# A change to a kernel

A Trainium2 kernel in Tile for eight cores. Each change is traced through the code before it is run; then its result is given, and at the end why.

## The kernel

This version passes the check below.

~~~python
import contextlib
import ml_dtypes
import numpy as np
import concourse.bass as bass
import concourse.tile as tile
from concourse import mybir
from concourse.kernels.custom_comms.operand import DstId, remote_transfer
from concourse.libnrt import (
    TRN2_NUM_CORES_PER_NODE,
    PhysicalAddress,
    get_dma_mask_from_physical,
    logical_to_physical_core_id,
)
F32 = mybir.dt.float32
BF = mybir.dt.bfloat16
AF = mybir.ActivationFunctionType
ALU = mybir.AluOpType
AX = mybir.AxisListType
NT = 1601
NB = 13
REM = NT - 12 * 128
LN2 = float(np.log(2.0))
GROUP = [list(range(8))]
def input_shard_spec():
    return {
        "x": (("core_a", "core_b"), None, None),
        "ctx_1024": (("core_a", "core_b"), None, None),
        "L0_attn_Wz_f": (None, "hbm"),
        "L0_attn_Wh_f": (None, "hbm"),
        "L0_attn_Wz_b": (None, "hbm"),
        "L0_attn_Wh_b": (None, "hbm"),
        "L0_attn_bz_f": ("hbm",),
        "L0_attn_bh_f": ("hbm",),
        "L0_attn_bz_b": ("hbm",),
        "L0_attn_bh_b": ("hbm",),
    }
def _consts():
    eye = np.eye(128, dtype=np.float32)
    bones = np.zeros((128, 4), np.float32)
    for g in range(4):
        bones[g * 32 : (g + 1) * 32, g] = 1.0
    cb = np.concatenate([eye, bones], axis=1)
    p = np.arange(128)
    fold = (p[:, None] % 64 == p[None, :] % 64).astype(np.float32) / 16.0
    return cb.astype(ml_dtypes.bfloat16), fold
def _arms(tc, engine=mybir.EngineType.Pool):
    for arm in tc.SwitchCoreId([engine], n=4 * TRN2_NUM_CORES_PER_NODE):
        base = arm.logical - arm.logical % 8
        here = base % TRN2_NUM_CORES_PER_NODE
        def peer(r, here=here, arm=arm):
            phys = logical_to_physical_core_id(here + r, arm.node_id_4, trn_type="TRN2")
            pa = PhysicalAddress.from_phys(phys)
            return DstId(rid=pa.rid, pnc=pa.pnc), get_dma_mask_from_physical(arm.pa.phys, phys)
        yield arm.logical % 8, peer
def kernel(tc, ins, outs):
    nc = tc.nc
    out = outs[0]
    pid = nc.partition_id()
    half = pid % 2
    cb_np, fold_np = _consts()
    cb_d = nc.inline_tensor(cb_np, name="cb_tab")
    fold_d = nc.inline_tensor(fold_np, name="fold_tab")
    V, S, P, T = nc.vector, nc.scalar, nc.gpsimd, nc.tensor
    with (
        tc.tile_pool(name="sb", bufs=1) as sb,
        tc.tile_pool(name="wk", bufs=2) as wk,
        tc.tile_pool(name="ps", bufs=4, space=bass.MemoryType.PSUM) as ps,
        tc.tile_pool(name="acc", bufs=4, space=bass.MemoryType.PSUM) as acc,
        contextlib.ExitStack() as stack,
    ):
        def pst(shape, dt=F32):
            return ps.tile(shape, dt, name="b", tag="b")
        def act(t):
            return acc.tile(t, F32, name="a", tag="a")
        hR = sb.tile([128, 2, 256], BF, name="hR")
        alls = sb.tile([128, 8, 2], F32, name="alls")
        every = sb.tile([128, 8, 2, 256], BF, name="every")
        cc = stack.enter_context(
            tc.collective(replica_groups=GROUP, shared_outs=[hR[:], alls[:], every[:]], sems=5)
        )
        stack.enter_context(tc.manual_schedule())
        def kp(ap):
            return ap.rearrange("(k p) e -> p k e", p=128)
        def row(ap):
            return ap.rearrange("(o d) -> o d", o=1)
        load = nc.sync.dma_start
        x = sb.tile([128, 4, 256], BF, name="x")
        for i in range(2):
            load(
                out=x[:, 2 * i : 2 * i + 2],
                in_=ins["x"][0, i * 256 : i * 256 + 256, :].rearrange("(n p) d -> p n d", p=128),
            )
        cbt = sb.tile([128, 132], BF, name="cbt")
        load(out=cbt[:], in_=cb_d[:])
        ident = cbt[:, 0:128]
        bones = cbt[:, 128:132]
        ctx = sb.tile([128, NB, 256], BF, name="ctx")
        c0 = ins["ctx_1024"][0]
        def load_ctx(i):
            load(
                out=ctx[:, 6 * i : 6 * i + 6, :],
                in_=c0[768 * i : 768 * i + 768, :].rearrange("(p n) d -> p n d", n=6),
            )
        load_ctx(0)
        Wz = sb.tile([128, 2, 2, 128], BF, name="Wz")
        Wh = sb.tile([128, 2, 2, 128], BF, name="Wh")
        for d, sfx in ((0, "f"), (1, "b")):
            for W, nm in ((Wz, "Wz"), (Wh, "Wh")):
                load(out=W[:, d], in_=kp(ins[f"L0_attn_{nm}_{sfx}"][:, :]))
        load_ctx(1)
        Wx = sb.tile([128, 3, 2, 256], BF, name="Wx")
        for i, nm in ((0, "Wq"), (1, "Wk")):
            load(out=Wx[:, i], in_=kp(ins[f"L0_xattn_{nm}"][:, :]))
        load(out=ctx[0:REM, 12, :], in_=c0[1536:NT, :])
        load(out=Wx[:, 2], in_=kp(ins["L0_xattn_Wv"][:, :]))
        Wo = sb.tile([128, 2, 2, 256], BF, name="Wo")
        wo4 = ins["L0_attn_W_out"][:, :].rearrange("(d h p) e -> h p d e", d=2, h=2)
        for k in range(2):
            src = half if k == 0 else 1 - half
            load(out=Wo[:, :, k, :], in_=wo4[bass.ds(src, 1)].rearrange("o p d e -> p (o d) e"))
        xo = sb.tile([128, 2, 256], BF, name="xo")
        load(out=xo[:], in_=ins["x"][0, bass.ds(half * 256, 256), :].rearrange("(n p) d -> p n d", p=128))
        keys = sb.tile([128, 32], BF, name="keys")
        for g in range(4):
            load(out=keys[g * 32 : g * 32 + 32, :], in_=ins[f"L0_ffn_sub_key{g % 2}"][:, :])
        Wf = sb.tile([128, 2, 512], BF, name="Wf")
        load(out=Wf[:], in_=kp(ins["L0_ffn_Wq"][:, :]))
        dn = sb.tile([128, 2, 256], BF, name="dn")
        load(out=dn[:], in_=kp(ins["L0_ffn_expert_down"][:, :]))
        up = sb.tile([128, 2, 256], BF, name="up")
        load(out=up[:], in_=kp(ins["L0_ffn_expert_up"][:, :]))
        fold = sb.tile([128, 128], F32, name="fold")
        load(out=fold[:], in_=fold_d[:])
        rows = sb.tile([4, 128], BF, name="rows")
        for i, nm in enumerate(("bz_f", "bz_b", "bh_f", "bh_b")):
            P.dma_start(out=rows[i : i + 1, :], in_=row(ins[f"L0_attn_{nm}"]))
        bo = sb.tile([1, 256], BF, name="bo")
        P.dma_start(out=bo[:], in_=row(ins["L0_attn_b_out"]))
        bq = sb.tile([1, 512], BF, name="bq")
        P.dma_start(out=bq[:], in_=row(ins["L0_ffn_bq"]))
        rows2 = sb.tile([2, 128], BF, name="rows2")
        wrm = sb.tile([128, 512], BF, name="wrm")
        V.memset(wrm[:], 0.0)
        ones = sb.tile([1, 256], BF, name="ones")
        V.memset(ones[:], 1.0)
        cst = sb.tile([128, 4], F32, name="cst")
        V.memset(cst[:, 0:1], 1e-5)
        V.memset(cst[:, 1:2], 0.0)
        V.memset(cst[:, 2:3], 10.0 * LN2)
        eps, zero, ln_half = cst[:, 0:1], cst[:, 1:2], cst[:, 2:3]
        kd = sb.tile([128, 128], BF, name="kd")
        Vp = sb.tile([128, NB, 257], BF, name="Vp")
        V.memset(kd[:], 0.0)
        V.memset(Vp[:, :, 256:257], 1.0)
        def rstd_of(dst, var):
            S.activation(dst, var, AF.Ln, bias=eps)
            S.activation(dst, dst, AF.Exp, bias=zero, scale=-0.5)
        def rnorm_of(dst, ss):
            S.activation(dst, ss, AF.Ln, bias=zero, scale=float(2**20))
            S.activation(dst, dst, AF.Exp, bias=ln_half, scale=-0.5)
        def mm(o, lhsT, rhs, start, stop):
            T.matmul(o, lhsT=lhsT, rhs=rhs, start=start, stop=stop)
        def warm(n):
            w = pst([128, 512])
            for _ in range(n):
                mm(w[:], wrm[:, 0:128], wrm[:], True, True)
        LNEXP = "natural_log_exp_and_others"
        S.preload_act_table_set(LNEXP)
        warm(9)
        st = sb.tile([128, 4, 6], F32, name="st1")
        mv = sb.tile([128, 4, 2], F32, name="mv1")
        rs = sb.tile([128, 4], F32, name="rs1")
        xn = sb.tile([128, 4, 256], BF, name="xn")
        xnT = sb.tile([128, 2, 512], BF, name="xnT")
        for i in range(2):
            for j in (2 * i, 2 * i + 1):
                V.bn_stats(st[:, j], x[:, j])
            for j in (2 * i, 2 * i + 1):
                V.bn_aggr(mv[:, j], st[:, j])
            rstd_of(rs[:, 2 * i : 2 * i + 2], mv[:, 2 * i : 2 * i + 2, 1])
        def norm1(j, eng):
            eng.tensor_scalar(xn[:, j], x[:, j], mv[:, j, 0:1], rs[:, j : j + 1], ALU.subtract, ALU.mult)
        xps = [pst([128, 2, 256], BF) for _ in range(2)]
        def tr1(j):
            for dh in range(2):
                T.transpose(
                    xps[j // 2][:, dh, (j % 2) * 128 : (j % 2) * 128 + 128], xn[:, j, dh * 128 : dh * 128 + 128], ident
                )
        norm1(0, V)
        norm1(1, V)
        norm1(3, P)
        norm1(2, V)
        for j in (0, 1, 2, 3):
            tr1(j)
        for i in range(2):
            V.tensor_copy(xnT[:, :, i * 256 : i * 256 + 256], xps[i][:])
        S.preload_act_table_set("sigmoid_and_others")
        pb = pst([128, 4])
        mm(pb[:], rows[:], ident[0:4, 0:4], True, True)
        bias = sb.tile([128, 4], F32, name="bias")
        bh5 = sb.tile([128, 2], F32, name="bh5")
        V.tensor_copy(bias[:], pb[:])
        V.tensor_scalar(bh5[:], pb[:, 2:4], 0.5, None, ALU.add)
        hT = sb.tile([128, 2, 512], BF, name="hT")
        pks, phs = [], []
        def proj(dr):
            pk, ph = act([128, 512]), act([128, 512])
            for W, p in ((Wz, pk), (Wh, ph)):
                for kt in range(2):
                    mm(p[:], W[:, dr, kt], xnT[:, kt], kt == 0, kt == 1)
            pks.append(pk)
            phs.append(ph)
        ctxT = sb.tile([128, 2, NB * 128], BF, name="ctxT")
        KpT = sb.tile([128, 2, NB * 128], BF, name="KpT")
        def pre_t(j0, jn, dh):
            pt = pst([128, 1024], BF)
            w = 0
            for j in range(jn):
                pr = REM if j0 + j == 12 else 128
                T.transpose(
                    pt[:, j * 128 : j * 128 + pr],
                    ctx[0:pr, j0 + j, dh * 128 : dh * 128 + 128],
                    ident[0:pr, 0:pr],
                )
                w += pr
            return ctxT[:, dh, j0 * 128 : j0 * 128 + w], pt[:, 0:w]
        proj(0)
        proj(1)
        cA = [pre_t(0, 6, dh) for dh in range(2)]
        for o, i in cA:
            V.tensor_copy(o, i)
        zs, sgs, as_, bs = [], [], [], []
        for dr in range(2):
            zs.append(wk.tile([128, 512], BF, name="z"))
            sgs.append(wk.tile([128, 512], BF, name="sg"))
            as_.append(wk.tile([128, 512], F32, name="a"))
            bs.append(wk.tile([128, 512], BF, name="b"))
        u = sb.tile([128, 512], BF, name="u")
        for dr in range(2):
            S.activation(zs[dr][:], pks[dr][:], AF.Sigmoid, bias=bias[:, dr : dr + 1])
            S.activation(sgs[dr][:], phs[dr][:], AF.Sigmoid, bias=bias[:, 2 + dr : 3 + dr])
            P.tensor_scalar(as_[dr][:], zs[dr][:], -1.0, 1.0, ALU.mult, ALU.add)
        S.activation(u[:], phs[1][:], AF.Identity, bias=bh5[:, 1:2])
        def send_h(dr):
            for r, peer in _arms(tc):
                dst, mask = peer(r ^ 1)
                o = (1 - r % 2) * 256
                cc.remote_dma_fused(
                    [
                        remote_transfer(
                            dst_ids=[dst], dma_engine_mask=mask, remote_sem=cc.sems[dr].sem,
                            src=hT[:, dr, o : o + 256], dst=hR[:, dr],
                        )
                    ]
                )
                cc.wait_inc(cc.sems[dr], bin(mask).count("1"), acquire=[hR[:, dr]])
        V.scalar_tensor_tensor(sgs[0][:], phs[0][:], bh5[:, 0:1], sgs[0][:], ALU.add, ALU.max)
        V.tensor_tensor(bs[0][:], zs[0][:], sgs[0][:], ALU.mult)
        V.tensor_tensor_scan(hT[:, 0], as_[0][:], bs[0][:], 0.0, ALU.mult, ALU.add)
        send_h(0)
        V.tensor_tensor(sgs[1][:], u[:], sgs[1][:], ALU.max)
        V.tensor_tensor(bs[1][:], zs[1][:], sgs[1][:], ALU.mult)
        V.tensor_tensor_scan(hT[:, 1], as_[1][:, ::-1], bs[1][:, ::-1], 0.0, ALU.mult, ALU.add)
        send_h(1)
        MT = sb.tile([128, 2, 256], BF, name="MT")
        pm = pst([128, 512])
        for dk in range(2):
            for e in range(2):
                mm(
                    pm[:, dk * 256 : dk * 256 + 256],
                    Wx[:, 1, e, dk * 128 : dk * 128 + 128], Wx[:, 0, e, :], e == 0, e == 1,
                )
        S.copy(MT[:].rearrange("p a b -> p (a b)"), pm[:])
        S.preload_act_table_set(LNEXP)
        for dh in range(2):
            o, i = pre_t(6, 7, dh)
            S.copy(o, i)
        WvT = sb.tile([128, 2, 256], BF, name="WvT")
        pv = pst([128, 2, 256], BF)
        for e in range(2):
            for d in range(2):
                T.transpose(pv[:, d, e * 128 : e * 128 + 128], Wx[:, 2, e, d * 128 : d * 128 + 128], ident)
        V.tensor_copy(WvT[:], pv[:])
        def pre_k(c, w, dq, eng):
            pk = pst([128, 512])
            for dk in range(2):
                mm(pk[:, 0:w], MT[:, dk, dq * 128 : dq * 128 + 128], ctxT[:, dk, c : c + w], dk == 0, dk == 1)
            eng(KpT[:, dq, c : c + w], pk[:, 0:w])
        def pre_v(j0, jn, eng):
            pv = pst([128, 2, 256])
            pr = REM if j0 == 12 else 128
            for j in range(jn):
                t = (j0 + j) * 128
                for d in range(2):
                    mm(pv[0:pr, j], ctxT[:, d, t : t + pr], WvT[:, d], d == 0, d == 1)
            eng(Vp[0:pr, j0 : j0 + jn, 0:256], pv[0:pr, 0:jn])
        pre_k(0, 512, 0, S.copy)
        pre_k(0, 512, 1, V.tensor_copy)
        pre_k(512, 512, 0, S.copy)
        pre_k(512, 512, 1, V.tensor_copy)
        pre_k(1024, 512, 0, S.copy)
        pre_k(1024, 512, 1, S.copy)
        px = act([128, 2, 256])
        for tb in range(2):
            o = px[:, tb]
            mm(o, ident, xo[:, tb], True, False)
            mm(o, ones[:, 0:128], bo[:], False, False)
            for dr in range(2):
                mm(o, hT[:, dr, bass.ds(half * 256 + tb * 128, 128)], Wo[:, dr, 0], False, False)
            for dr in range(2):
                mm(o, hR[:, dr, tb * 128 : tb * 128 + 128], Wo[:, dr, 1], False, dr == 1)
        for dq in range(2):
            pre_k(1536, REM, dq, S.copy)
        def ln_tiles(nm):
            return (
                sb.tile([128, 2, 6], F32, name="st" + nm),
                sb.tile([128, 2, 2], F32, name="mv" + nm),
                sb.tile([128, 2], F32, name="rs" + nm),
                sb.tile([128, 2, 256], BF, name="y" + nm),
                sb.tile([128, 2, 256], BF, name="T" + nm),
            )
        def ln_stats(L, src, tb):
            s, m, r, y, t = L
            V.bn_stats(s[:, tb], src[:, tb])
            V.bn_aggr(m[:, tb], s[:, tb])
            rstd_of(r[:, tb : tb + 1], m[:, tb, 1:2])
        def ln_apply(L, src, tb):
            s, m, r, y, t = L
            V.tensor_scalar(y[:, tb], src[:, tb], m[:, tb, 0:1], r[:, tb : tb + 1], ALU.subtract, ALU.mult)
            p = pst([128, 2, 128], BF)
            for d in range(2):
                T.transpose(p[:, d], y[:, tb, d * 128 : d * 128 + 128], ident)
            return p
        def ln_evict(L, p, tb):
            V.tensor_copy(L[4][:, :, tb * 128 : tb * 128 + 128], p[:])
        L2 = ln_tiles("2")
        ln_stats(L2, px, 0)
        ln_stats(L2, px, 1)
        pre_v(12, 1, S.copy)
        pre_v(0, 2, S.copy)
        p0 = ln_apply(L2, px, 0)
        p1 = ln_apply(L2, px, 1)
        ln_evict(L2, p0, 0)
        ln_evict(L2, p1, 1)
        qT = L2[4]
        PT = sb.tile([128, NB, 256], BF, name="PT")
        po = [act([128, 257]) for _ in range(2)]
        bl = [[12]] + [[j, j + 1] for j in range(0, 12, 2)]
        def dots(blk):
            pr = REM if blk[0] == 12 else 128
            pd = pst([128, 2, 256])
            for i, t in enumerate(blk):
                for d in range(2):
                    mm(pd[0:pr, i], KpT[:, d, t * 128 : t * 128 + pr], qT[:, d], d == 0, d == 1)
            S.activation(
                PT[0:pr, blk[0] : blk[0] + len(blk)], pd[0:pr, 0 : len(blk)], AF.Exp, bias=zero[0:pr], scale=1.0 / 16
            )
        def av(blk, s):
            pr = REM if blk[0] == 12 else 128
            for t in blk:
                mm(po[s][:], PT[0:pr, t, s * 128 : s * 128 + 128], Vp[0:pr, t], t == 12, t == 11)
        ksq = sb.tile([128, 32], F32, name="ksq")
        kss = sb.tile([128, 1], F32, name="kss")
        x2 = sb.tile([128, 2, 256], F32, name="x2")
        dots(bl[0])
        dots(bl[1])
        pre_v(2, 2, V.tensor_copy)
        dots(bl[2])
        pre_v(4, 2, V.tensor_copy)
        av(bl[0], 0)
        dots(bl[3])
        pre_v(6, 2, V.tensor_copy)
        av(bl[1], 0)
        V.tensor_copy(x2[:], px[:])
        dots(bl[4])
        pre_v(8, 2, V.tensor_copy)
        av(bl[2], 0)
        dots(bl[5])
        pre_v(10, 2, V.tensor_copy)
        av(bl[3], 0)
        dots(bl[6])
        for b in bl[4:]:
            av(b, 0)
        V.tensor_tensor(ksq[:], keys[:], keys[:], ALU.mult)
        V.reduce_sum(kss[:], ksq[:], axis=AX.X)
        V.tensor_scalar(kss[:], kss[:], 1e-24, None, ALU.max)
        rnorm_of(kss[:], kss[:])
        for g in range(4):
            s = slice(g * 32, g * 32 + 32)
            V.tensor_scalar(kd[s, s], keys[s, :], kss[s, :], None, ALU.mult)
        x3 = sb.tile([128, 2, 256], F32, name="x3")
        rz = sb.tile([128, 2], F32, name="rz")
        L3 = ln_tiles("3")
        hT3 = L3[4]
        def resid(s):
            V.reciprocal(rz[:, s : s + 1], po[s][:, 256:257])
            V.scalar_tensor_tensor(
                x3[:, s], po[s][:, 0:256], rz[:, s : s + 1], x2[:, s], ALU.mult, ALU.add
            )
            ln_stats(L3, x3, s)
        pqs, pes = [], []
        def queries(s):
            pq = act([128, 4, 128])
            ts = slice(s * 128, s * 128 + 128)
            for hp in range(4):
                mm(pq[:, hp], bq[:, hp * 128 : hp * 128 + 128], ones[:, 0:128], True, False)
                for d in range(2):
                    mm(pq[:, hp], Wf[:, d, hp * 128 : hp * 128 + 128], hT3[:, d, ts], False, d == 1)
            pqs.append(pq)
        def experts(s):
            pe = pst([128, 2, 128])
            ts = slice(s * 128, s * 128 + 128)
            for e in range(2):
                for d in range(2):
                    mm(pe[:, e], dnT[:, d, e * 128 : e * 128 + 128], hT3[:, d, ts], d == 0, d == 1)
            pes.append(pe)
        sq = sb.tile([128, 2, 6], F32, name="stq")
        e2 = sb.tile([128, 2], F32, name="e2")
        resid(0)
        av(bl[0], 1)
        av(bl[1], 1)
        av(bl[2], 1)
        KB = sb.tile([128, 128], BF, name="KB")
        dnT = sb.tile([128, 2, 256], BF, name="dnT")
        pkd = pst([128, 128], BF)
        T.transpose(pkd[:], kd[:], ident)
        pd = pst([128, 2, 256], BF)
        for e in range(2):
            for d in range(2):
                T.transpose(pd[:, d, e * 128 : e * 128 + 128], dn[:, e, d * 128 : d * 128 + 128], ident)
        for b in bl[3:]:
            av(b, 1)
        p0 = ln_apply(L3, x3, 0)
        ln_evict(L3, p0, 0)
        V.tensor_copy(KB[:], pkd[:])
        V.tensor_copy(dnT[:], pd[:])
        queries(0)
        resid(1)
        experts(0)
        V.bn_stats(sq[:, 0], pqs[0][:].rearrange("p a b -> p (a b)"))
        p1 = ln_apply(L3, x3, 1)
        ln_evict(L3, p1, 1)
        queries(1)
        V.bn_stats(sq[:, 1], pqs[1][:].rearrange("p a b -> p (a b)"))
        V.bn_aggr(e2[:], sq[:])
        V.scalar_tensor_tensor(e2[:, 1:2], e2[:, 0:1], e2[:, 0:1], e2[:, 1:2], ALU.mult, ALU.add)
        experts(1)
        for i, nm in enumerate(("bn_gamma", "bn_beta")):
            P.dma_start(
                out=rows2[i : i + 1, :].rearrange("o (k d) -> o k d", k=2),
                in_=row(ins[f"L0_ffn_{nm}"]).unsqueeze(1).broadcast_to([1, 2, 64]),
            )
        cc.remote_dma_broadcast_einops(alls[:], e2[:], remote_sem=cc.sems[2], repeat="R p f -> S p R f")
        cc.wait_inc(cc.sems[2], 16, acquire=[alls[:]])
        pg = pst([128, 2])
        mm(pg[:], rows2[:], ident[0:2, 0:2], True, True)
        gb = sb.tile([128, 3], F32, name="gb")
        V.tensor_copy(gb[:, 0:2], pg[:])
        V.tensor_scalar(gb[:, 2:3], pg[:, 0:1], -1.0, None, ALU.mult)
        G = sb.tile([128, 2, 256], BF, name="G")
        S.preload_act_table_set("gelu_and_others")
        for s in range(2):
            S.activation(G[:, :, s * 128 : s * 128 + 128], pes[s][:], AF.Gelu, bias=zero)
        S.preload_act_table_set(LNEXP)
        pf = pst([128, 8, 2])
        mm(pf[:].rearrange("p a b -> p (a b)"), fold[:], alls[:].rearrange("p a b -> p (a b)"), True, True)
        mb = sb.tile([128, 3], F32, name="mb")
        V.reduce_sum(mb[:, 0:2], pf[:].rearrange("p r f -> p f r"), axis=AX.X)
        V.scalar_tensor_tensor(mb[:, 2:3], mb[:, 0:1], mb[:, 0:1], mb[:, 1:2], ALU.mult, ALU.subtract)
        ab = sb.tile([128, 3], F32, name="ab")
        rb = sb.tile([128, 1], F32, name="rb")
        S.activation(rb[:], mb[:, 2:3], AF.Ln, bias=eps, scale=-1.0)
        S.activation(rb[:], rb[:], AF.Exp, bias=zero, scale=-0.5)
        V.tensor_tensor(ab[:, 2:3], rb[:], gb[:, 2:3], ALU.mult)
        V.tensor_tensor(ab[:, 0:1], rb[:], gb[:, 0:1], ALU.mult)
        V.scalar_tensor_tensor(ab[:, 1:2], mb[:, 0:1], ab[:, 2:3], gb[:, 1:2], ALU.mult, ALU.add)
        qh = sb.tile([128, 2, 4, 128], BF, name="qh")
        qs = sb.tile([128, 2, 4, 128], BF, name="qs")
        fl = "p a b -> p (a b)"
        V.tensor_scalar(
            qh[:, 0].rearrange(fl), pqs[0][:].rearrange(fl), ab[:, 0:1], ab[:, 1:2], ALU.mult, ALU.add
        )
        S.activation(qs[:, 0], pqs[0][:], AF.Square, bias=ab[:, 1:2], scale=ab[:, 0:1])
        S.activation(qh[:, 1], pqs[1][:], AF.Identity, bias=ab[:, 1:2], scale=ab[:, 0:1])
        scs, nns, s1s, rns, m8s = [], [], [], [], []
        def scores(tb):
            sc = act([128, 8, 2, 32])
            nn = pst([128, 16])
            for hp in range(4):
                mm(sc[:, 2 * hp : 2 * hp + 2].rearrange("p a b c -> p (a b c)"), qh[:, tb, hp], KB[:], True, True)
            for hp in range(4):
                mm(nn[:, hp * 4 : hp * 4 + 4], qs[:, tb, hp], bones, True, True)
            scs.append(sc)
            nns.append(nn)
            s1s.append(wk.tile([128, 8, 32], F32, name="s1"))
            rns.append(wk.tile([128, 8, 2], F32, name="rn"))
            m8s.append(wk.tile([128, 8, 2, 8], F32, name="m8"))
        def norms(tb):
            rnf = rns[tb][:].rearrange("p a b -> p (a b)")
            V.tensor_scalar(rnf, nns[tb][:], 1e-24, None, ALU.max)
            rnorm_of(rnf, rnf)
        def tops(tb, s):
            for h in range(8):
                V.max(m8s[tb][:, h, s], scs[tb][:, h, s])
        def bc(ap, n):
            return ap.unsqueeze(2).broadcast_to([128, 8, n])
        u1s, k1s, t4s, P1s = [], [], [], []
        for tb in range(2):
            u1s.append(wk.tile([128, 8, 32], F32, name="u1"))
            k1s.append(wk.tile([128, 8, 32], F32, name="k1"))
            t4s.append(wk.tile([128, 8, 3, 8], F32, name="t4"))
            P1s.append(wk.tile([128, 32, 8], BF, name="P1"))
        def side1(tb):
            u1, k1, rn, m8 = u1s[tb], k1s[tb], rns[tb], m8s[tb]
            P.tensor_tensor(u1[:], s1s[tb][:], bc(m8[:, :, 1, 0], 32), ALU.subtract)
            P.tensor_tensor(u1[:], u1[:], bc(rn[:, :, 1], 32), ALU.mult)
            V.tensor_tensor(k1[:], scs[tb][:, :, 1], bc(m8[:, :, 1, 3], 32), ALU.is_ge)
            S.activation(u1[:], u1[:], AF.Exp, bias=zero)
            P.tensor_tensor(P1s[tb][:].rearrange("p j h -> p h j"), k1[:], u1[:], ALU.mult)
        def side0(tb):
            sc, rn, m8, t4 = scs[tb], rns[tb], m8s[tb], t4s[tb]
            V.tensor_tensor(t4[:, :, 0:2], m8[:], m8[:, :, :, 0:1].broadcast_to([128, 8, 2, 8]), ALU.subtract)
            V.tensor_tensor(t4[:, :, 2], sc[:, :, 0, 0:8], bc(m8[:, :, 0, 0], 8), ALU.subtract)
            V.tensor_tensor(t4[:, :, 0:2], t4[:, :, 0:2], rn[:].unsqueeze(3).broadcast_to([128, 8, 2, 8]), ALU.mult)
            V.tensor_tensor(t4[:, :, 2], t4[:, :, 2], bc(rn[:, :, 0], 8), ALU.mult)
            S.activation(t4[:], t4[:], AF.Exp, bias=zero)
        pws = []
        def weights(tb):
            sc, m8, t4 = scs[tb], m8s[tb], t4s[tb]
            k0 = wk.tile([128, 8, 8], F32, name="k0")
            P0 = wk.tile([128, 8, 8], BF, name="P0")
            Z = wk.tile([128, 8, 2], F32, name="Z")
            R = wk.tile([128, 1], F32, name="R")
            V.tensor_tensor(k0[:], sc[:, :, 0, 0:8], bc(m8[:, :, 0, 3], 8), ALU.is_ge)
            V.reduce_sum(Z[:], t4[:, :, 0:2, 0:4], axis=AX.X)
            V.reciprocal(Z[:], Z[:])
            V.tensor_tensor(k0[:], k0[:], t4[:, :, 2], ALU.mult)
            V.tensor_tensor(k0[:], k0[:], bc(Z[:, :, 0], 8), ALU.mult)
            V.tensor_tensor(P0[:].rearrange("p i h -> p h i"), k0[:], bc(Z[:, :, 1], 8), ALU.mult)
            V.reduce_sum(R[:], k0[:].rearrange("p a b -> p (a b)"), axis=AX.X)
            V.tensor_scalar(R[:], R[:], -1.0, 8.0, ALU.mult, ALU.add)
            prod = wk.tile([128, 8, 32, 8], BF, name="prod")
            pw = pst([128, 2, 128])
            for e in range(2):
                es = slice(e * 4, e * 4 + 4)
                V.tensor_tensor(
                    prod[:, es],
                    P0[:, es].unsqueeze(2).broadcast_to([128, 4, 32, 8]),
                    P1s[tb][:].unsqueeze(1).broadcast_to([128, 4, 32, 8]),
                    ALU.mult,
                )
                if e == 1:
                    V.tensor_tensor(prod[:, 7, 31, 0:1], prod[:, 7, 31, 0:1], R[:], ALU.add)
                for h in range(8):
                    mm(pw[:, e], prod[:, es, :, h].rearrange("p a b -> p (a b)"), ident, h == 0, h == 7)
            pws.append(pw)
        yo = sb.tile([128, 2, 256], BF, name="yo")
        GW = sb.tile([128, 2, 256], BF, name="GW")
        def finish(tb):
            tbs = slice(tb * 128, tb * 128 + 128)
            py = pst([128, 256])
            for e in range(2):
                V.tensor_tensor(GW[:, e, tbs], G[:, e, tbs], pws[tb][:, e], ALU.mult)
                mm(py[:], GW[:, e, tbs], up[:, e], e == 0, e == 1)
            V.tensor_tensor(yo[:, tb], py[:], x3[:, tb], ALU.add)
            for r, peer in _arms(tc):
                if r != 0:
                    dst, mask = peer(0)
                    cc.remote_dma_fused(
                        [
                            remote_transfer(
                                dst_ids=[dst], dma_engine_mask=mask, remote_sem=cc.sems[3 + tb].sem,
                                src=yo[:, tb], dst=every[:, r, tb],
                            )
                        ]
                    )
                else:
                    n = sum(bin(peer(q)[1]).count("1") for q in range(1, 8))
                    cc.wait_inc(cc.sems[3 + tb], n, acquire=[every[:, :, tb]])
            def rows_of(k, b0, b1):
                o = k * 256 + tb * 128
                return out[b0:b1, o : o + 128, :].rearrange("b p d -> p b d")
            for r, _ in _arms(tc, mybir.EngineType.SP):
                if r == 0:
                    nc.sync.dma_start(out=rows_of(0, 0, 1), in_=yo[:, tb : tb + 1, :])
                    nc.sync.dma_start(out=rows_of(0, 1, 4), in_=every[:, 2::2, tb, :])
                    nc.sync.dma_start(out=rows_of(1, 0, 4), in_=every[:, 1::2, tb, :])
        scores(0)
        norms(0)
        S.copy(s1s[0][:], scs[0][:, :, 1, :])
        S.activation(qs[:, 1], pqs[1][:], AF.Square, bias=ab[:, 1:2], scale=ab[:, 0:1])
        scores(1)
        S.copy(s1s[1][:], scs[1][:, :, 1, :])
        tops(0, 1)
        tops(0, 0)
        side1(0)
        side0(0)
        norms(1)
        tops(1, 1)
        weights(0)
        tops(1, 0)
        side1(1)
        side0(1)
        finish(0)
        weights(1)
        finish(1)
~~~

## The check

Each version is built for the chip and then run in the instruction-level simulator with its race detector on. The run must end, and the outputs must be finite and agree with the reference within bounds. A version can fail by a data race, a semaphore race, a deadlock, NaN or inf, wrong values, a read of memory that it has not written, or a refusal by the build. The simulator fills memory that was never written with NaN and refuses most reads of bytes that still belong to an earlier tile. Tile gives a tile its slot at its first write; tiles of one tag take their slots in the order in which the code first writes them, while other ready work may be reordered; a deadlock over slots is found when the kernel is built. The race detector takes semaphore waits and drains, with what follows from them, as order. Queue order serves between TensorE's matmuls and transposes, except in the row-tile case below; on another engine it does not order a compute instruction's write after an earlier compute instruction's read, whatever the distance. It also counts as data races, when nothing orders them, two engines on one PSUM bank and 32-partition quadrant, reads included; two matmuls from different row tiles of one tiling mode into one bank and quadrant; and two Pool instructions in which different Q7 cores both read or both write the same 16 partitions, the cores being counted from each operand's start partition. A wait on an engine's compute instruction covers its earlier compute instructions. Most reads of SBUF or PSUM bytes last written under another tensor's name are refused, padding included.

## Change 1, to the kernel above

~~~diff
--- before.py
+++ after.py
@@ -65,7 +65,8 @@
         tc.tile_pool(name="sb", bufs=1) as sb,
         tc.tile_pool(name="wk", bufs=2) as wk,
         tc.tile_pool(name="ps", bufs=4, space=bass.MemoryType.PSUM) as ps,
-        tc.tile_pool(name="acc", bufs=4, space=bass.MemoryType.PSUM) as acc,
+        tc.tile_pool(name="acc", bufs=3, space=bass.MemoryType.PSUM) as acc,
+        tc.tile_pool(name="wps", bufs=1, space=bass.MemoryType.PSUM) as wps,
         contextlib.ExitStack() as stack,
     ):
         def pst(shape, dt=F32):
@@ -75,8 +76,12 @@
         hR = sb.tile([128, 2, 256], BF, name="hR")
         alls = sb.tile([128, 8, 2], F32, name="alls")
         every = sb.tile([128, 8, 2, 256], BF, name="every")
+        Kp = sb.tile([128, 2, NT], BF, name="Kp")
+        Vp = sb.tile([128, NB, 257], BF, name="Vp")
         cc = stack.enter_context(
-            tc.collective(replica_groups=GROUP, shared_outs=[hR[:], alls[:], every[:]], sems=5)
+            tc.collective(
+                replica_groups=GROUP, shared_outs=[hR[:], alls[:], every[:], Kp[:], Vp[:]], sems=7
+            )
         )
         stack.enter_context(tc.manual_schedule())
         def kp(ap):
@@ -94,25 +99,22 @@
         load(out=cbt[:], in_=cb_d[:])
         ident = cbt[:, 0:128]
         bones = cbt[:, 128:132]
-        ctx = sb.tile([128, NB, 256], BF, name="ctx")
+        ctx = sb.tile([128, 7, 256], BF, name="ctx")
         c0 = ins["ctx_1024"][0]
-        def load_ctx(i):
-            load(
-                out=ctx[:, 6 * i : 6 * i + 6, :],
-                in_=c0[768 * i : 768 * i + 768, :].rearrange("(p n) d -> p n d", n=6),
-            )
-        load_ctx(0)
+        load(
+            out=ctx[:, 0:6, :],
+            in_=c0[bass.ds(half * 800, 768), :].rearrange("(p n) d -> p n d", n=6),
+        )
         Wz = sb.tile([128, 2, 2, 128], BF, name="Wz")
         Wh = sb.tile([128, 2, 2, 128], BF, name="Wh")
         for d, sfx in ((0, "f"), (1, "b")):
             for W, nm in ((Wz, "Wz"), (Wh, "Wh")):
                 load(out=W[:, d], in_=kp(ins[f"L0_attn_{nm}_{sfx}"][:, :]))
-        load_ctx(1)
         Wx = sb.tile([128, 3, 2, 256], BF, name="Wx")
-        for i, nm in ((0, "Wq"), (1, "Wk")):
+        for i, nm in ((0, "Wq"), (1, "Wk"), (2, "Wv")):
             load(out=Wx[:, i], in_=kp(ins[f"L0_xattn_{nm}"][:, :]))
-        load(out=ctx[0:REM, 12, :], in_=c0[1536:NT, :])
-        load(out=Wx[:, 2], in_=kp(ins["L0_xattn_Wv"][:, :]))
+        load(out=ctx[0:32, 6, :], in_=c0[bass.ds(half * 800 + 768, 32), :])
+        load(out=ctx[32:33, 6, :], in_=c0[1600:NT, :])
         Wo = sb.tile([128, 2, 2, 256], BF, name="Wo")
         wo4 = ins["L0_attn_W_out"][:, :].rearrange("(d h p) e -> h p d e", d=2, h=2)
         for k in range(2):
@@ -149,7 +151,6 @@
         V.memset(cst[:, 2:3], 10.0 * LN2)
         eps, zero, ln_half = cst[:, 0:1], cst[:, 1:2], cst[:, 2:3]
         kd = sb.tile([128, 128], BF, name="kd")
-        Vp = sb.tile([128, NB, 257], BF, name="Vp")
         V.memset(kd[:], 0.0)
         V.memset(Vp[:, :, 256:257], 1.0)
         def rstd_of(dst, var):
@@ -160,13 +161,13 @@
             S.activation(dst, dst, AF.Exp, bias=ln_half, scale=-0.5)
         def mm(o, lhsT, rhs, start, stop):
             T.matmul(o, lhsT=lhsT, rhs=rhs, start=start, stop=stop)
-        def warm(n):
-            w = pst([128, 512])
+        wt = wps.tile([128, 512], F32, name="wt")
+        def warm(n, w=512):
             for _ in range(n):
-                mm(w[:], wrm[:, 0:128], wrm[:], True, True)
+                mm(wt[:, 0:w], wrm[:, 0:128], wrm[:, 0:w], True, True)
         LNEXP = "natural_log_exp_and_others"
         S.preload_act_table_set(LNEXP)
-        warm(9)
+        warm(10)
         st = sb.tile([128, 4, 6], F32, name="st1")
         mv = sb.tile([128, 4, 2], F32, name="mv1")
         rs = sb.tile([128, 4], F32, name="rs1")
@@ -186,49 +187,45 @@
                 T.transpose(
                     xps[j // 2][:, dh, (j % 2) * 128 : (j % 2) * 128 + 128], xn[:, j, dh * 128 : dh * 128 + 128], ident
                 )
+        ctxT = sb.tile([128, 2, 801], BF, name="ctxT")
+        def pre_t(dh):
+            pt = pst([128, 1024], BF)
+            for j in range(6):
+                T.transpose(pt[:, j * 128 : j * 128 + 128], ctx[:, j, dh * 128 : dh * 128 + 128], ident)
+            return pt
         norm1(0, V)
         norm1(1, V)
-        norm1(3, P)
+        tr1(0)
+        tr1(1)
+        V.tensor_copy(xnT[:, :, 0:256], xps[0][:])
         norm1(2, V)
-        for j in (0, 1, 2, 3):
-            tr1(j)
-        for i in range(2):
-            V.tensor_copy(xnT[:, :, i * 256 : i * 256 + 256], xps[i][:])
+        norm1(3, V)
+        cA0 = pre_t(0)
+        tr1(2)
+        tr1(3)
+        V.tensor_copy(xnT[:, :, 256:512], xps[1][:])
+        cA1 = pre_t(1)
+        V.tensor_copy(ctxT[:, 0, 0:768], cA0[:, 0:768])
         S.preload_act_table_set("sigmoid_and_others")
-        pb = pst([128, 4])
-        mm(pb[:], rows[:], ident[0:4, 0:4], True, True)
-        bias = sb.tile([128, 4], F32, name="bias")
-        bh5 = sb.tile([128, 2], F32, name="bh5")
-        V.tensor_copy(bias[:], pb[:])
-        V.tensor_scalar(bh5[:], pb[:, 2:4], 0.5, None, ALU.add)
         hT = sb.tile([128, 2, 512], BF, name="hT")
         pks, phs = [], []
         def proj(dr):
-            pk, ph = act([128, 512]), act([128, 512])
+            pk = act([128, 512])
+            ph = act([128, 512]) if dr == 0 else pst([128, 512])
             for W, p in ((Wz, pk), (Wh, ph)):
                 for kt in range(2):
                     mm(p[:], W[:, dr, kt], xnT[:, kt], kt == 0, kt == 1)
             pks.append(pk)
             phs.append(ph)
-        ctxT = sb.tile([128, 2, NB * 128], BF, name="ctxT")
-        KpT = sb.tile([128, 2, NB * 128], BF, name="KpT")
-        def pre_t(j0, jn, dh):
-            pt = pst([128, 1024], BF)
-            w = 0
-            for j in range(jn):
-                pr = REM if j0 + j == 12 else 128
-                T.transpose(
-                    pt[:, j * 128 : j * 128 + pr],
-                    ctx[0:pr, j0 + j, dh * 128 : dh * 128 + 128],
-                    ident[0:pr, 0:pr],
-                )
-                w += pr
-            return ctxT[:, dh, j0 * 128 : j0 * 128 + w], pt[:, 0:w]
         proj(0)
+        pb = wt[:, 0:4]
+        mm(pb, rows[:], ident[0:4, 0:4], True, True)
+        bias = sb.tile([128, 4], F32, name="bias")
+        bh5 = sb.tile([128, 2], F32, name="bh5")
+        V.tensor_copy(bias[:], pb)
+        V.tensor_scalar(bh5[:], pb[:, 2:4], 0.5, None, ALU.add)
         proj(1)
-        cA = [pre_t(0, 6, dh) for dh in range(2)]
-        for o, i in cA:
-            V.tensor_copy(o, i)
+        V.tensor_copy(ctxT[:, 1, 0:768], cA1[:, 0:768])
         zs, sgs, as_, bs = [], [], [], []
         for dr in range(2):
             zs.append(wk.tile([128, 512], BF, name="z"))
@@ -271,35 +268,60 @@
                     Wx[:, 1, e, dk * 128 : dk * 128 + 128], Wx[:, 0, e, :], e == 0, e == 1,
                 )
         S.copy(MT[:].rearrange("p a b -> p (a b)"), pm[:])
-        S.preload_act_table_set(LNEXP)
+        pr = pst([128, 2, 33], BF)
         for dh in range(2):
-            o, i = pre_t(6, 7, dh)
-            S.copy(o, i)
+            T.transpose(pr[:, dh], ctx[0:33, 6, dh * 128 : dh * 128 + 128], ident[0:33, 0:33])
+        S.copy(ctxT[:, :, 768:801], pr[:])
         WvT = sb.tile([128, 2, 256], BF, name="WvT")
         pv = pst([128, 2, 256], BF)
         for e in range(2):
             for d in range(2):
                 T.transpose(pv[:, d, e * 128 : e * 128 + 128], Wx[:, 2, e, d * 128 : d * 128 + 128], ident)
-        V.tensor_copy(WvT[:], pv[:])
+        S.copy(WvT[:], pv[:])
         def pre_k(c, w, dq, eng):
             pk = pst([128, 512])
             for dk in range(2):
                 mm(pk[:, 0:w], MT[:, dk, dq * 128 : dq * 128 + 128], ctxT[:, dk, c : c + w], dk == 0, dk == 1)
-            eng(KpT[:, dq, c : c + w], pk[:, 0:w])
+            o = c if c < 768 else 1536
+            eng(Kp[:, dq, o : o + w], pk[:, 0:w])
         def pre_v(j0, jn, eng):
             pv = pst([128, 2, 256])
-            pr = REM if j0 == 12 else 128
+            pr = 33 if j0 == 6 else 128
             for j in range(jn):
                 t = (j0 + j) * 128
                 for d in range(2):
                     mm(pv[0:pr, j], ctxT[:, d, t : t + pr], WvT[:, d], d == 0, d == 1)
-            eng(Vp[0:pr, j0 : j0 + jn, 0:256], pv[0:pr, 0:jn])
-        pre_k(0, 512, 0, S.copy)
-        pre_k(0, 512, 1, V.tensor_copy)
-        pre_k(512, 512, 0, S.copy)
-        pre_k(512, 512, 1, V.tensor_copy)
-        pre_k(1024, 512, 0, S.copy)
-        pre_k(1024, 512, 1, S.copy)
+            o = j0 if j0 < 6 else 12
+            eng(Vp[0:pr, o : o + jn, 0:256], pv[0:pr, 0:jn])
+        for dq in range(2):
+            pre_k(0, 512, dq, S.copy)
+        for dq in range(2):
+            pre_k(512, 256, dq, S.copy)
+        for dq in range(2):
+            pre_k(768, 33, dq, S.copy)
+        S.preload_act_table_set(LNEXP)
+        pre_v(6, 1, V.tensor_copy)
+        pre_v(0, 2, V.tensor_copy)
+        pre_v(2, 2, S.copy)
+        pre_v(4, 2, S.copy)
+        def send_ctx(k):
+            for r, peer in _arms(tc):
+                dst, mask = peer(r ^ 1)
+                if k == 0:
+                    pairs = ((Kp[:, :, 0:768], Kp[:, :, 768:1536]), (Kp[:, :, 1536:1568], Kp[:, :, 1569:1601]))
+                else:
+                    pairs = ((Vp[:, 0:6], Vp[:, 6:12]), (Vp[0:32, 12], Vp[33:65, 12]))
+                for a, b in pairs:
+                    cc.remote_dma_fused(
+                        [
+                            remote_transfer(
+                                dst_ids=[dst], dma_engine_mask=mask, remote_sem=cc.sems[5 + k].sem, src=a, dst=b
+                            )
+                        ]
+                    )
+                cc.wait_inc(cc.sems[5 + k], 2 * bin(mask).count("1"), acquire=[b for _, b in pairs])
+        send_ctx(0)
+        send_ctx(1)
         px = act([128, 2, 256])
         for tb in range(2):
             o = px[:, tb]
@@ -309,8 +331,6 @@
                 mm(o, hT[:, dr, bass.ds(half * 256 + tb * 128, 128)], Wo[:, dr, 0], False, False)
             for dr in range(2):
                 mm(o, hR[:, dr, tb * 128 : tb * 128 + 128], Wo[:, dr, 1], False, dr == 1)
-        for dq in range(2):
-            pre_k(1536, REM, dq, S.copy)
         def ln_tiles(nm):
             return (
                 sb.tile([128, 2, 6], F32, name="st" + nm),
@@ -336,8 +356,6 @@
         L2 = ln_tiles("2")
         ln_stats(L2, px, 0)
         ln_stats(L2, px, 1)
-        pre_v(12, 1, S.copy)
-        pre_v(0, 2, S.copy)
         p0 = ln_apply(L2, px, 0)
         p1 = ln_apply(L2, px, 1)
         ln_evict(L2, p0, 0)
@@ -345,49 +363,40 @@
         qT = L2[4]
         PT = sb.tile([128, NB, 256], BF, name="PT")
         po = [act([128, 257]) for _ in range(2)]
-        bl = [[12]] + [[j, j + 1] for j in range(0, 12, 2)]
+        bl = [[j, j + 1] for j in range(0, 12, 2)] + [[12]]
         def dots(blk):
             pr = REM if blk[0] == 12 else 128
             pd = pst([128, 2, 256])
             for i, t in enumerate(blk):
                 for d in range(2):
-                    mm(pd[0:pr, i], KpT[:, d, t * 128 : t * 128 + pr], qT[:, d], d == 0, d == 1)
+                    mm(pd[0:pr, i], Kp[:, d, t * 128 : t * 128 + pr], qT[:, d], d == 0, d == 1)
             S.activation(
                 PT[0:pr, blk[0] : blk[0] + len(blk)], pd[0:pr, 0 : len(blk)], AF.Exp, bias=zero[0:pr], scale=1.0 / 16
             )
         def av(blk, s):
             pr = REM if blk[0] == 12 else 128
             for t in blk:
-                mm(po[s][:], PT[0:pr, t, s * 128 : s * 128 + 128], Vp[0:pr, t], t == 12, t == 11)
+                mm(po[s][:], PT[0:pr, t, s * 128 : s * 128 + 128], Vp[0:pr, t], t == 0, t == 12)
         ksq = sb.tile([128, 32], F32, name="ksq")
         kss = sb.tile([128, 1], F32, name="kss")
         x2 = sb.tile([128, 2, 256], F32, name="x2")
-        dots(bl[0])
-        dots(bl[1])
-        pre_v(2, 2, V.tensor_copy)
-        dots(bl[2])
-        pre_v(4, 2, V.tensor_copy)
-        av(bl[0], 0)
-        dots(bl[3])
-        pre_v(6, 2, V.tensor_copy)
-        av(bl[1], 0)
-        V.tensor_copy(x2[:], px[:])
-        dots(bl[4])
-        pre_v(8, 2, V.tensor_copy)
-        av(bl[2], 0)
-        dots(bl[5])
-        pre_v(10, 2, V.tensor_copy)
-        av(bl[3], 0)
-        dots(bl[6])
-        for b in bl[4:]:
-            av(b, 0)
         V.tensor_tensor(ksq[:], keys[:], keys[:], ALU.mult)
         V.reduce_sum(kss[:], ksq[:], axis=AX.X)
         V.tensor_scalar(kss[:], kss[:], 1e-24, None, ALU.max)
+        V.tensor_copy(x2[:], px[:])
+        dots(bl[0])
+        dots(bl[1])
         rnorm_of(kss[:], kss[:])
         for g in range(4):
             s = slice(g * 32, g * 32 + 32)
             V.tensor_scalar(kd[s, s], keys[s, :], kss[s, :], None, ALU.mult)
+        KB = sb.tile([128, 128], BF, name="KB")
+        dnT = sb.tile([128, 2, 256], BF, name="dnT")
+        for i in range(2, 7):
+            dots(bl[i])
+            av(bl[i - 2], 0)
+        av(bl[5], 0)
+        av(bl[6], 0)
         x3 = sb.tile([128, 2, 256], F32, name="x3")
         rz = sb.tile([128, 2], F32, name="rz")
         L3 = ln_tiles("3")
@@ -417,29 +426,24 @@
         sq = sb.tile([128, 2, 6], F32, name="stq")
         e2 = sb.tile([128, 2], F32, name="e2")
         resid(0)
-        av(bl[0], 1)
-        av(bl[1], 1)
-        av(bl[2], 1)
-        KB = sb.tile([128, 128], BF, name="KB")
-        dnT = sb.tile([128, 2, 256], BF, name="dnT")
+        for b in bl:
+            av(b, 1)
         pkd = pst([128, 128], BF)
         T.transpose(pkd[:], kd[:], ident)
         pd = pst([128, 2, 256], BF)
         for e in range(2):
             for d in range(2):
                 T.transpose(pd[:, d, e * 128 : e * 128 + 128], dn[:, e, d * 128 : d * 128 + 128], ident)
-        for b in bl[3:]:
-            av(b, 1)
         p0 = ln_apply(L3, x3, 0)
-        ln_evict(L3, p0, 0)
+        S.copy(hT3[:, :, 0:128], p0[:])
+        queries(0)
+        resid(1)
         V.tensor_copy(KB[:], pkd[:])
         V.tensor_copy(dnT[:], pd[:])
-        queries(0)
-        resid(1)
+        p1 = ln_apply(L3, x3, 1)
+        S.copy(hT3[:, :, 128:256], p1[:])
+        V.bn_stats(sq[:, 0], pqs[0][:].rearrange("p a b -> p (a b)"))
         experts(0)
-        V.bn_stats(sq[:, 0], pqs[0][:].rearrange("p a b -> p (a b)"))
-        p1 = ln_apply(L3, x3, 1)
-        ln_evict(L3, p1, 1)
         queries(1)
         V.bn_stats(sq[:, 1], pqs[1][:].rearrange("p a b -> p (a b)"))
         V.bn_aggr(e2[:], sq[:])
@@ -480,28 +484,33 @@
         V.tensor_scalar(
             qh[:, 0].rearrange(fl), pqs[0][:].rearrange(fl), ab[:, 0:1], ab[:, 1:2], ALU.mult, ALU.add
         )
-        S.activation(qs[:, 0], pqs[0][:], AF.Square, bias=ab[:, 1:2], scale=ab[:, 0:1])
         S.activation(qh[:, 1], pqs[1][:], AF.Identity, bias=ab[:, 1:2], scale=ab[:, 0:1])
-        scs, nns, s1s, rns, m8s = [], [], [], [], []
+        S.activation(qs[:, 0], qh[:, 0], AF.Square, bias=zero)
+        sc0s, sc1s, nns, s1s, rns, m8s = [], [], [], [], [], []
         def scores(tb):
-            sc = act([128, 8, 2, 32])
-            nn = pst([128, 16])
-            for hp in range(4):
-                mm(sc[:, 2 * hp : 2 * hp + 2].rearrange("p a b c -> p (a b c)"), qh[:, tb, hp], KB[:], True, True)
+            sc1 = pst([128, 4, 2, 32])
+            sc0 = pst([128, 4, 2, 32])
+            nn = act([128, 16])
+            kb = KB[:].rearrange("p (h s k) -> p h s k", h=2, s=2)
+            for s, sc in ((1, sc1), (0, sc0)):
+                for hp in range(4):
+                    mm(sc[:, hp], qh[:, tb, hp], kb[:, :, s], True, True)
             for hp in range(4):
                 mm(nn[:, hp * 4 : hp * 4 + 4], qs[:, tb, hp], bones, True, True)
-            scs.append(sc)
+            sc0s.append(sc0[:].rearrange("p a b k -> p (a b) k"))
+            sc1s.append(sc1[:].rearrange("p a b k -> p (a b) k"))
             nns.append(nn)
             s1s.append(wk.tile([128, 8, 32], F32, name="s1"))
             rns.append(wk.tile([128, 8, 2], F32, name="rn"))
             m8s.append(wk.tile([128, 8, 2, 8], F32, name="m8"))
+            S.copy(s1s[tb][:], sc1s[tb])
         def norms(tb):
             rnf = rns[tb][:].rearrange("p a b -> p (a b)")
             V.tensor_scalar(rnf, nns[tb][:], 1e-24, None, ALU.max)
             rnorm_of(rnf, rnf)
-        def tops(tb, s):
-            for h in range(8):
-                V.max(m8s[tb][:, h, s], scs[tb][:, h, s])
+        def tops(tb, s, hs=range(8)):
+            for h in hs:
+                V.max(m8s[tb][:, h, s], (sc0s, s1s)[s][tb][:, h])
         def bc(ap, n):
             return ap.unsqueeze(2).broadcast_to([128, 8, n])
         u1s, k1s, t4s, P1s = [], [], [], []
@@ -514,24 +523,24 @@
             u1, k1, rn, m8 = u1s[tb], k1s[tb], rns[tb], m8s[tb]
             P.tensor_tensor(u1[:], s1s[tb][:], bc(m8[:, :, 1, 0], 32), ALU.subtract)
             P.tensor_tensor(u1[:], u1[:], bc(rn[:, :, 1], 32), ALU.mult)
-            V.tensor_tensor(k1[:], scs[tb][:, :, 1], bc(m8[:, :, 1, 3], 32), ALU.is_ge)
+            V.tensor_tensor(k1[:], s1s[tb][:], bc(m8[:, :, 1, 3], 32), ALU.is_ge)
             S.activation(u1[:], u1[:], AF.Exp, bias=zero)
             P.tensor_tensor(P1s[tb][:].rearrange("p j h -> p h j"), k1[:], u1[:], ALU.mult)
         def side0(tb):
-            sc, rn, m8, t4 = scs[tb], rns[tb], m8s[tb], t4s[tb]
+            sc, rn, m8, t4 = sc0s[tb], rns[tb], m8s[tb], t4s[tb]
             V.tensor_tensor(t4[:, :, 0:2], m8[:], m8[:, :, :, 0:1].broadcast_to([128, 8, 2, 8]), ALU.subtract)
-            V.tensor_tensor(t4[:, :, 2], sc[:, :, 0, 0:8], bc(m8[:, :, 0, 0], 8), ALU.subtract)
+            V.tensor_tensor(t4[:, :, 2], sc[:, :, 0:8], bc(m8[:, :, 0, 0], 8), ALU.subtract)
             V.tensor_tensor(t4[:, :, 0:2], t4[:, :, 0:2], rn[:].unsqueeze(3).broadcast_to([128, 8, 2, 8]), ALU.mult)
             V.tensor_tensor(t4[:, :, 2], t4[:, :, 2], bc(rn[:, :, 0], 8), ALU.mult)
             S.activation(t4[:], t4[:], AF.Exp, bias=zero)
         pws = []
         def weights(tb):
-            sc, m8, t4 = scs[tb], m8s[tb], t4s[tb]
+            sc, m8, t4 = sc0s[tb], m8s[tb], t4s[tb]
             k0 = wk.tile([128, 8, 8], F32, name="k0")
             P0 = wk.tile([128, 8, 8], BF, name="P0")
             Z = wk.tile([128, 8, 2], F32, name="Z")
             R = wk.tile([128, 1], F32, name="R")
-            V.tensor_tensor(k0[:], sc[:, :, 0, 0:8], bc(m8[:, :, 0, 3], 8), ALU.is_ge)
+            V.tensor_tensor(k0[:], sc[:, :, 0:8], bc(m8[:, :, 0, 3], 8), ALU.is_ge)
             V.reduce_sum(Z[:], t4[:, :, 0:2, 0:4], axis=AX.X)
             V.reciprocal(Z[:], Z[:])
             V.tensor_tensor(k0[:], k0[:], t4[:, :, 2], ALU.mult)
@@ -540,7 +549,7 @@
             V.reduce_sum(R[:], k0[:].rearrange("p a b -> p (a b)"), axis=AX.X)
             V.tensor_scalar(R[:], R[:], -1.0, 8.0, ALU.mult, ALU.add)
             prod = wk.tile([128, 8, 32, 8], BF, name="prod")
-            pw = pst([128, 2, 128])
+            pw = act([128, 2, 128])
             for e in range(2):
                 es = slice(e * 4, e * 4 + 4)
                 V.tensor_tensor(
@@ -558,7 +567,7 @@
         GW = sb.tile([128, 2, 256], BF, name="GW")
         def finish(tb):
             tbs = slice(tb * 128, tb * 128 + 128)
-            py = pst([128, 256])
+            py = act([128, 256])
             for e in range(2):
                 V.tensor_tensor(GW[:, e, tbs], G[:, e, tbs], pws[tb][:, e], ALU.mult)
                 mm(py[:], GW[:, e, tbs], up[:, e], e == 0, e == 1)
@@ -586,19 +595,17 @@
                     nc.sync.dma_start(out=rows_of(0, 1, 4), in_=every[:, 2::2, tb, :])
                     nc.sync.dma_start(out=rows_of(1, 0, 4), in_=every[:, 1::2, tb, :])
         scores(0)
+        tops(0, 0)
         norms(0)
-        S.copy(s1s[0][:], scs[0][:, :, 1, :])
-        S.activation(qs[:, 1], pqs[1][:], AF.Square, bias=ab[:, 1:2], scale=ab[:, 0:1])
+        S.activation(qs[:, 1], qh[:, 1], AF.Square, bias=zero)
         scores(1)
-        S.copy(s1s[1][:], scs[1][:, :, 1, :])
         tops(0, 1)
-        tops(0, 0)
         side1(0)
         side0(0)
         norms(1)
+        tops(1, 0)
         tops(1, 1)
         weights(0)
-        tops(1, 0)
         side1(1)
         side0(1)
         finish(0)
~~~

### Trace

1. The hunks, in order.
- Pools: `acc` goes from 4 to 3 banks, and a new one-bank `wps` holds `wt`. `Kp` and `Vp` become shared outputs, with 7 semaphores.
- `ctx` shrinks to 7 blocks: a half of 800 tokens per core, plus token 1600 on both cores.
- `warm` writes `wt`, and `pb` becomes `wt[:, 0:4]`.
- The transposes are reordered. `ctxT` is 801 wide and `ph` of direction 1 moves to tag `b`.
- The remainder is transposed into `pr [128, 2, 33]` bf16. `pre_k` and `pre_v` cover one half, and `send_ctx` swaps halves through sems 5 and 6.
- `bl` puts block 12 last, and the `start`/`stop` tests of `av` follow.
- `KB`, `dnT` and the evictions move.
- `scores` splits into `sc1` and `sc0` on tag `b`; `nn`, `pw` and `py` move to tag `a`.

2. PSUM space. 4 + 3 + 1 = 8 banks, which is all there is. Each tile fits 2 KiB: `pt` of 1024 bf16 is 2048 bytes, and `sc1` is 1 KiB. This fits.

3. Tag `a`, three slots. First writes run pk0, ph0, pk1, px, po0, po1, pq0, pq1, nn0, nn1, pw0, py0, pw1, py1.
- px takes pk0's slot after the first sigmoid. po0 and po1 follow ph0 and pk1.
- pq0 needs px free; `V.tensor_copy(x2[:], px[:])` stands earlier. pq1 needs po0, freed by `resid(0)`. nn0 needs po1, freed by `resid(1)`.
- nn1 and pw0 need pq0 and pq1. Their last readers are the two `qh` writes, since `qs` now reads `qh`.
- py0 needs nn0, freed by `norms(0)`. pw1 needs nn1, freed by `norms(1)`. py1 needs pw0, freed by the `GW` products of `finish(0)`.

Every release precedes the need in code order on each engine, so no cycle forms.

4. Tag `b`, four slots. It starts with xps0, cA0, xps1, cA1. ph1 needs xps0, copied before. pm, pr and pv follow xps1, cA0 and cA1, all evicted by V.
- Near the end, pkd, pd, p0 and p1 take the four slots. pe0 then needs one of them, and the `KB` and `dnT` copies stand before `experts(0)`.
- pe0, pe1, pg and pf are four. Gelu, V's small reads of pg and its `reduce_sum` of pf free them, then sc1_0, sc0_0, sc1_1 and sc0_1 are four. Nothing on tag `b` is written later.

This closes.

5. `wt`. The warm matmuls and `mm(pb, ...)` are all TensorE, with start True, in queue order. V reads `pb` after its matmul, and nobody writes `wt` again. The bank belongs to this tile alone.

6. Index arithmetic. Core half h loads tokens 800h to 800h+767 as blocks 0 to 5, then 800h+768 to 800h+799 into rows 0 to 31 of block 6, and token 1600 into row 32. `pre_k(768, 33, ...)` writes `Kp` columns 1536 to 1568; `pre_v(6, 1, ...)` writes `Vp[0:33, 12]`. The peer supplies columns 768 to 1535 and 1569 to 1600, and blocks 6 to 11 and rows 33 to 64. The total is 768 + 768 + 33 + 32 = 1601. Key column j*128+p and value row p of block j name the same token on both sides. The order differs between halves, but softmax sums do not depend on it. Token 1600 is counted once.

7. Are the sent bytes written? `Vp[:, 0:6]` includes column 256, set by `V.memset(Vp[:, :, 256:257], 1.0)`, and columns 0 to 255 by three `pre_v` calls. `Vp[0:32, 12]` and `Kp[:, :, 1536:1568]` are written too. `dots` and `av` read peer regions named in `acquire`. No read goes uncovered.

8. Does the peer's write to `Vp[:, 6:12]`, ones included, race with the local memset of column 256? The memset precedes the scan into `hT` on V. `send_h(0)` waits for that scan, and a wait on an engine's compute instruction covers its earlier compute instructions. The peer's Pool arm waits on `cc.sems[0]`, then issues `send_ctx(1)` later on the same queue. So memset, send, peer's wait, peer's write form a chain, and both writers store 1.0. Closed by `cc.wait_inc(cc.sems[dr], ...)`.

9. Semaphores. Each of sems 5 and 6 gets two transfers of popcount(mask) increments, and the single wait asks for `2 * bin(mask).count("1")`. Only the full sum can pass it, and each semaphore has one use. Both cores send before waiting, so no circular wait arises.

10. Is the remainder transpose sound? `T.transpose(pr[:, dh], ctx[0:33, 6, ...], ident[0:33, 0:33])` has 33 bf16 outputs. For dh = 1 they start at element 33, byte 66, which is element-aligned but not word-aligned. The Trainium skill's PSUM page says that a PE transpose of 2-byte elements writes pairs into one 4-byte word, the second slot taking the other half of the first's word. So e0 goes to slot 33 and e1 to slot 32, e2 to 35 and e3 to 34, and so on; e32 goes to 65 and a zero to 64. On silicon that replaces token 32 of dh = 0 and shuffles dh = 1. The old code's odd run of 65 began at element 768 and was last, so it was harmless. This is a real hardware fault.

11. Would the check notice? All results are finite, so no NaN comes of it. At most 33 keys per core, 65 of 1601 after the exchange, have half their features exchanged with another key. Their value sum is almost kept, because it is mostly a permutation. With spread-out weights the attention output moves by a small share of an already averaged quantity, which then joins the residual. Whether that exceeds the bounds cannot be computed here. Whether the simulator pairs the slots, or the builder rejects byte 66, is not in the printed lines.

12. Scores. `kb` splits KB's columns as (h s k), so `kb[:, :, s]` is 2 x 32 columns, matching `sc[:, hp]` of 64. The merge "(a b) k" gives head 2*hp+h as before. All starts are True on disjoint columns and nothing accumulates. `s1s` is an fp32 copy, so the `is_ge` in `side1` compares like with like.

13. ScalarE tables and `av`. The sigmoid set serves copies until `S.preload_act_table_set(LNEXP)`, which precedes the next Ln. In `av`, block 0 starts each group and t = 12 ends it; `po` banks hold nothing else. `S.copy(hT3...)` precedes `queries`. All in order.

14. Weighing. Slots, semaphores, coverage and the memset chain close. The riskiest new remote access is the peer's write over the ones column, closed by the `send_h` wait. The open point is the odd-start transpose: by the skill it misplaces values on the chip, with an effect on the output that looks small. The forecast is a narrow pass, with wrong values or a refusal at that transpose as the alternatives.

Verdict before the run: it passes the check (chance of passing: 54 in 100).

### Result

The version was refused by the build.

~~~text
AssertionError: expected contiguous dims after the partition dim: ap=[[3202, 128], [1601, 2], [1, 768]]
~~~

## Trying a fix

The message prints a remote operand as [[3202, 128], [1601, 2], [1, 768]]. This is `Kp[:, :, 0:768]` in `send_ctx(0)`: a row has 2 * 1601 = 3202 elements, and two runs of 768 lie 1601 apart. The added pairs set off the refusal; the 32-column pair has the same gap. Each transfer needs one run per partition, so `Kp` must be cut by its middle index, and the wait must count four transfers. The `Vp` operands are contiguous already. Two other slips need mending. Step 8 takes `cc.wait_inc` for a Pool wait, but it only declares a count. The memset of all ones therefore meets the peer's write of column 256 unordered; each core should set only its own blocks. Step 10's odd start needs a pitch of 34.

~~~diff
--- before.py
+++ after.py
@@ -153,5 +153,6 @@
         kd = sb.tile([128, 128], BF, name="kd")
         V.memset(kd[:], 0.0)
-        V.memset(Vp[:, :, 256:257], 1.0)
+        V.memset(Vp[:, 0:6, 256:257], 1.0)
+        V.memset(Vp[0:33, 12, 256:257], 1.0)
         def rstd_of(dst, var):
             S.activation(dst, var, AF.Ln, bias=eps)
@@ -269,8 +270,8 @@
                 )
         S.copy(MT[:].rearrange("p a b -> p (a b)"), pm[:])
-        pr = pst([128, 2, 33], BF)
+        pr = pst([128, 2, 34], BF)
         for dh in range(2):
-            T.transpose(pr[:, dh], ctx[0:33, 6, dh * 128 : dh * 128 + 128], ident[0:33, 0:33])
-        S.copy(ctxT[:, :, 768:801], pr[:])
+            T.transpose(pr[:, dh, 0:33], ctx[0:33, 6, dh * 128 : dh * 128 + 128], ident[0:33, 0:33])
+        S.copy(ctxT[:, :, 768:801], pr[:, :, 0:33])
         WvT = sb.tile([128, 2, 256], BF, name="WvT")
         pv = pst([128, 2, 256], BF)
@@ -309,5 +310,9 @@
                 dst, mask = peer(r ^ 1)
                 if k == 0:
-                    pairs = ((Kp[:, :, 0:768], Kp[:, :, 768:1536]), (Kp[:, :, 1536:1568], Kp[:, :, 1569:1601]))
+                    pairs = [
+                        (Kp[:, d, i : i + w], Kp[:, d, o : o + w])
+                        for d in range(2)
+                        for i, o, w in ((0, 768, 768), (1536, 1569, 32))
+                    ]
                 else:
                     pairs = ((Vp[:, 0:6], Vp[:, 6:12]), (Vp[0:32, 12], Vp[33:65, 12]))
@@ -320,5 +325,5 @@
                         ]
                     )
-                cc.wait_inc(cc.sems[5 + k], 2 * bin(mask).count("1"), acquire=[b for _, b in pairs])
+                cc.wait_inc(cc.sems[5 + k], len(pairs) * bin(mask).count("1"), acquire=[b for _, b in pairs])
         send_ctx(0)
         send_ctx(1)
~~~

Every `Kp` operand becomes one run of 768 or 32 elements, and the announced count follows the number of pairs. Local and remote writes of `Vp` no longer overlap; the peer delivers its ones in rows 33 to 64 and blocks 6 to 11. The padded transpose tile still fits one bank. The remaining risk is the transfer from partitions 0 to 31 into 33 to 64, whose rules are not printed, and whatever the early refusal hid. A pass is somewhat likelier than not. Chance of passing: 62 in 100.

The patched version failed with a data race.

~~~text
concourse.bass_interp.WorkerRaceCondition: Worker process crashed during simulation: 1 (exit code 1), 4 (exit code 1), 8 (exit code 1)
Worker 1 raised bass_rust.RaceCondition: Multi-core race on Kp_119: prior op issued by core 0, current op issued by core 1 (detected on core 0)
WRITE(Kp_119) without proper synchronization with prior op WRITE(Kp_119) which is core 0 Activation instruction #14, but this WRITE is only synchronized with core 0 Activation instructions through #0.
The two writes touch different bytes of one aligned 4-byte SBUF block, which the hardware read-modify-writes as a unit.
Prior Instruction I-2363 : ACT TensorCopy wait:S[PE_88]>=53 out=[dt.bfloat16@Kp_119_set+1601:[[3202, 128], [1, 512]]] in=[dt.float32@b_2360_set:[[512, 128], [1, 512]]]  update:S[Activation_88]++1 layer=timed_kernel
[cut]
~~~

### A second try, on top of the first

The build now passes, so the contiguity fault is gone and a fault it hid shows. `Kp` has 3202 two-byte elements per partition, two rows of 1601. On core 0, `pre_k(0, 512, 1, ...)` writes from element 1601, the upper half of the word of elements 1600 and 1601. Core 1's write, cut from the report, is likely `Kp[:, 0, 1569:1601]`, which ends in that word's lower half. No wait orders them. The odd pitch also splits a word at 767 and 768 for d = 1, and the odd start splits one at 1568 and 1569 for d = 0. A pitch of 1602 cures the first two. For the third, the peer's 32 columns need a landing tile, copied in locally after their count. `Vp` needs nothing: 6 * 257 and 12 * 257 are even, and rows 33 to 64 are other partitions.

~~~diff
--- before.py
+++ after.py
@@ -77,9 +77,10 @@
         alls = sb.tile([128, 8, 2], F32, name="alls")
         every = sb.tile([128, 8, 2, 256], BF, name="every")
-        Kp = sb.tile([128, 2, NT], BF, name="Kp")
+        Kp = sb.tile([128, 2, NT + 1], BF, name="Kp")
+        Kr = sb.tile([128, 2, 32], BF, name="Kr")
         Vp = sb.tile([128, NB, 257], BF, name="Vp")
         cc = stack.enter_context(
             tc.collective(
-                replica_groups=GROUP, shared_outs=[hR[:], alls[:], every[:], Kp[:], Vp[:]], sems=7
+                replica_groups=GROUP, shared_outs=[hR[:], alls[:], every[:], Kp[:], Kr[:], Vp[:]], sems=7
             )
         )
@@ -310,9 +311,6 @@
                 dst, mask = peer(r ^ 1)
                 if k == 0:
-                    pairs = [
-                        (Kp[:, d, i : i + w], Kp[:, d, o : o + w])
-                        for d in range(2)
-                        for i, o, w in ((0, 768, 768), (1536, 1569, 32))
-                    ]
+                    pairs = [(Kp[:, d, 0:768], Kp[:, d, 768:1536]) for d in range(2)]
+                    pairs += [(Kp[:, d, 1536:1568], Kr[:, d]) for d in range(2)]
                 else:
                     pairs = ((Vp[:, 0:6], Vp[:, 6:12]), (Vp[0:32, 12], Vp[33:65, 12]))
@@ -398,4 +396,5 @@
         KB = sb.tile([128, 128], BF, name="KB")
         dnT = sb.tile([128, 2, 256], BF, name="dnT")
+        S.copy(Kp[:, :, 1569:1601], Kr[:])
         for i in range(2, 7):
             dots(bl[i])
~~~

Remote writes into `Kp` now cover only columns 768 to 1535, which start and end on words in both rows, and `Kr` has no local writer. The copy waits for four transfers through `acquire` and stands before block 12 is read. It shares the word of 1568 with an earlier ScalarE write, already complete through the reuse of tag `b` slots. The risk left is a further race in the exchange of `Vp`, or a fault later in the run. Chance of passing: 72 in 100.

The patched version passed the check.

The pass confirms the two `Kp` cures together. The `Vp` memsets and the pitch of 34 had no run of their own, and the patched version was not run on a chip. "This is `Kp[:, :, 0:768]`" is too sure: `Kp[:, :, 768:1536]` has the same pattern. The second try left out one more shared word: for d = 1, the peer's column 1535 and the local column 1536 lay in one word, which the pitch of 1602 also parts. "Need a landing tile" is too strong: the peer's 32 columns could come first. The ScalarE copy holds the core's own blocks 4 and 5 for the peer.

## Why change 1 failed

The first rule comes from the message: the dims after the partition dim of an SBUF operand of `remote_transfer`, as called here, must be contiguous. Before the change this held for each remote operand, such as `hT[:, dr, o : o + 256]`, and the keys in `KpT` were written locally only.

The build stopped before a second fault could show. Its rule comes from the race report: a write to part of an aligned 4-byte SBUF block rewrites the whole block. An engine's write and an unordered transfer, here ScalarE's and the peer's, must therefore keep out of each other's words, not only out of each other's bytes. In the kernel before the change, no engine of the core wrote `hR`, `alls` or `every`, the buffers that a peer writes, and the slices of different senders in `alls` and `every`, 8 and 512 bytes long, meet on whole words.

On a chip. The build refuses this version, so no program exists and nothing reaches a chip.

The trace in hindsight. Steps 7 and 9 passed the operands of `send_ctx` by asking only whether the bytes were written and the counts matched. Neither formed an access pattern for `Kp`, and step 1 names `Kp` without its shape, `[128, 2, NT]`. Step 6 placed local and remote columns side by side without asking on which side of a 4-byte word each boundary falls.

Step 8 is false. `cc.wait_inc` only declares a count and does not hold the Pool queue, so the chain that was to order the ones memset before the peer's write to `Vp[:, 6:12]` does not exist as argued. Step 14 repeats the error. The patched version sets ones only in the core's own part of `Vp`; whether the overlap would have been reported was not run.

Step 10's account of the odd-start transpose matches the PSUM page, and the patched version starts both runs on a word. Step 11's "exchanged" is inexact: e1 is lost into the first run, and token 31 reads the zero.

To carry over. When a change sends a new slice by remote transfer, write out its steps and counts per partition for source and destination, and check that the dims after the partition form one unbroken run. Then check that each boundary with bytes that an engine writes unordered falls on a 4-byte word.
